# Graph neural network layers with relational edge passes, GCN and GAT

A Trainium2 kernel in raw Bass, and a series of changes to it. Each change is traced through the code, then its result is given.

`edge_pass` walks the sorted edges in `LOOPS` trips of `NB` = 4 batches, each batch holding `G` = 8 tiles handled as four pairs. GpSimd gathers node rows into `rows[b]`, the scalar engine stages indices and edge fields and scales the rows, and the vector engine builds the one-hot matrices `od` and `os`. For each pair the tensor engine first multiplies one-hots into `blk_ps`, then adds one-hot times rows into `sums`. The vector engine's `take` adds the `blk_ps` product to the preceding slot of `blk` times the `SAME` field and writes the sum into a slot of `blk`, which the sync engine stores to DRAM if `cells[k] < CELLS`. Counting semaphores order the work, among them `oh_ready`, `blk_mm` and `blk_taken` per pair or tile, `scaled`, `pe_done` and `blk_free` per batch.

## The inputs

The reference program's inputs, by name, type and shape:

~~~text
x: float32 [3125, 128]
src: int32 [100000]
dst: int32 [100000]
edge_type_32: int32 [100000]
edge_weight: float32 [100000]
edge_weight1: float32 [100000, 1]
L0_gnn_weight: float32 [128, 128]
L0_gnn_bias: float32 [128]
L0_gnn_u: float32 [128]
L1_gnn_weight: float32 [8, 128, 128]
L1_gnn_w_comp: float32 [32, 8]
L1_gnn_loop_weight: float32 [128, 128]
L1_gnn_h_bias: float32 [128]
L2_gnn_W: float32 [128, 128]
L2_gnn_bias: float32 [128]
L2_gnn_prelu_a: float32 [1]
L3_gnn_gcn_w: float32 [128, 128]
L3_gnn_gcn_b: float32 [128]
L3_gnn_gat_w: float32 [128, 256]
L3_gnn_att_src: float32 [2, 128]
L3_gnn_att_dst: float32 [2, 128]
L3_gnn_gat_b: float32 [128]
L3_gnn_ln_gamma: float32 [128]
L3_gnn_ln_beta: float32 [128]
~~~

## The kernel

This version passes the check below. Parts that the changes do not touch are left out, as marked.

~~~python
import concourse.bass as bass
from concourse import mybir
from contextlib import ExitStack
F32 = mybir.dt.float32
BF16 = mybir.dt.bfloat16
F16 = mybir.dt.float16
I32 = mybir.dt.int32
ALU = mybir.AluOpType
ACT = mybir.ActivationFunctionType
AX = mybir.AxisListType
P = 128
N = 3125
F = 128
E = 100000
R = 32
B = 8
NT = -(-N // P)
TAIL = N - (NT - 1) * P
W = 2 * P
NW = -(-N // W)
CELLS = NT * NW
CW = CELLS + (-CELLS) % 8
EP = 125
EC = E // EP
G = 8
KS = 4
T = -(-((E + CELLS * P) // P) // (4 * G)) * 4 * G
NR = 8
(S_LOC, D_LOC, W_SIG, W_RAW, W_REL, SRC, SRC_REL, DST, CELL, D_LO, D_HI, W_A, W_B, W_C, NF) = range(15)
SAME = DST
EPS = 1e-05
STOP = 9
VECS = ["L0_gnn_bias", "L1_gnn_h_bias", "L2_gnn_bias", "L3_gnn_gcn_b", "L3_gnn_gat_b", "L3_gnn_ln_gamma", "L3_gnn_ln_beta"]
(B0, B1, B2, B_GCN, B_GAT, GAMMA, BETA) = range(len(VECS))
NTAB = -(-T // P)
def linker(eng, sem, base=0):
    count = [0]
    def link(ins):
        count[0] += 1
        ins.then_inc(sem, 1)
        eng.wait_ge(sem, base + count[0])
        return count[0]
    return link
def bcast(ap, shape):
    return ap.broadcast_to(shape)
def layer_norm(nc, v, link, var_ready, std_ready, out, x, scratch, sq, st, relu=True, nth=1):
    full = [P, NT, F]
# ... lines 48 to 59 left out
def root_of_variance(nc, act, var_ready, std_ready, st, nth=1):
    act.wait_ge(var_ready, nth)
    nc.scalar.activation(st[:, 1, :], st[:, 1, :], ACT.Sqrt).then_inc(std_ready, 1)
def program(nc, A, out):
    with ExitStack() as ctx:
        ctx.enter_context(nc.allow_non_contiguous_dma(reason="small tables"))
        sb = lambda name, shape, dt, c=ctx: c.enter_context(nc.sbuf_tensor(name, shape, dt))
        ps = lambda name, shape, dt, c=ctx: c.enter_context(nc.psum_tensor(name, shape, dt))
        sem = lambda name: ctx.enter_context(nc.semaphore(name))
        dram = lambda name, shape, dt: nc.dram_tensor(name, shape, dt).ap()
        M = {}
# ... lines 71 to 85 left out
        D = {}
# ... lines 87 to 93 left out
        D["adj2"] = dram("adj2", [CELLS + 1, P, W], F32)
        D["rows"] = dram("rows", [4 * NT, P], F32)
        with ExitStack() as edges:
            M["edge"] = sb("edge", [EP, EC, NF], F32, edges)
            prepare(nc, A, M, D, edges, sem)
            sort_edges(nc, M, D, sem)
        with ExitStack() as passes:
# ... lines 101 to 107 left out
            if STOP == 0:
                return dump(nc, M, out, sem)
            relation_tables(nc, M, D, sem)
            edge_pass(nc, A, M, D, sem, 1)
        if STOP == 1:
            return dump(nc, M, out, sem)
        layer2(nc, A, M, D, sem)
        if STOP == 2:
            return dump(nc, M, out, sem)
        gcn(nc, A, M, D, sem)
        if STOP == 3:
            M["x"] = M["h"]
            return dump(nc, M, out, sem)
        gat(nc, A, M, D, out, sem)
def prepare(nc, A, M, D, outer, sem):
    with ExitStack() as ctx:
        sb = lambda name, shape, dt: ctx.enter_context(nc.sbuf_tensor(name, shape, dt))
        ps = lambda name, shape, dt: ctx.enter_context(nc.psum_tensor(name, shape, dt))
        edge, x, h = M["edge"], M["x"], M["h"]
        M["iota_cell"] = outer.enter_context(nc.sbuf_tensor("iota_cell", [P, CW], F16))
        M["tri"] = outer.enter_context(nc.sbuf_tensor("tri", [P, P], BF16))
        M["rest"] = outer.enter_context(nc.sbuf_tensor("rest", [P, P], BF16))
        M["base_row"] = outer.enter_context(nc.sbuf_tensor("base_row", [1, KS, CW], F32))
        M["blank"] = outer.enter_context(nc.sbuf_tensor("blank", [P, T, NR], F32))
# ... lines 132 to 198 left out
        def _(act):
            act.wait_ge(loaded, 80)
            nc.scalar.activation(edge[:, :, W_SIG], w0[:, :], ACT.Sigmoid).then_inc(sig_done, 1)
            nc.scalar.activation(edge[:, :, W_RAW], w0[:, :], ACT.Copy).then_inc(sig_done, 1)
            nc.scalar.activation(edge[:, :, W_REL], w1[:, :], ACT.Copy).then_inc(sig_done, 1)
            nc.scalar.activation(edge[:, :, SRC], src[:, :], ACT.Copy).then_inc(sig_done, 1)
            nc.scalar.activation(edge[:, :, DST], dst[:, :], ACT.Copy).then_inc(sig_done, 1)
            root_of_variance(nc, act, var_ready, std_ready, M["stats"])
        @block.vector
# ... lines 208 to 303 left out
def sort_edges(nc, M, D, sem):
    with ExitStack() as ctx:
        sb = lambda name, shape, dt: ctx.enter_context(nc.sbuf_tensor(name, shape, dt))
        ps = lambda name, shape, dt: ctx.enter_context(nc.psum_tensor(name, shape, dt))
        edge = M["edge"]
        NG = 4
        LOOPS = EC // (2 * G)
        stage = sb("stage", [EP, 2, G, NF], F32)
        oh = sb("oh_cell", [EP, NG, KS, CW], BF16)
        junk = sb("junk", [EP, KS, CW], BF16)
# ... lines 314 to 319 left out
        deg = ps("deg_ps", [P, 4, NT], F32)
        stage_ready, oh_ready, tri_done, sel_done = sem("stage_ready"), sem("oh_ready"), sem("tri_done"), sem("sel_done")
        pos_ready, deg_ready, deg_used, dve = sem("pos_ready"), sem("deg_ready"), sem("deg_used"), sem("sort_dve")
        sent = [sem(f"sent{b}") for b in range(2)]
# ... lines 324 to 326 left out
        def _(act):
            def stage_batch(i, b, first=False):
                if not first:
                    act.wait_ge(sent[b], i * (16 * G))
                    act.wait_ge(deg_used, i * 2 + (b + 1))
                nc.scalar.activation(stage[:, b, :, :], edge[:, bass.ds(i * (2 * G) + b * G, G), :],
                                     ACT.Copy).then_inc(stage_ready, 1)
            for b in range(2):
                stage_batch(0, b, first=True)
            with act.Fori(1, LOOPS) as i:
                for b in range(2):
                    stage_batch(i, b)
        @block.gpsimd
        def _(pool):
            with pool.Fori(0, LOOPS) as i:
                for b in range(2):
                    pool.wait_ge(pos_ready, i * 2 + (b + 1))
                    pool.sem_inc(batch_seen, 1)
                    for k in range(G):
                        nc.gpsimd.indirect_dma_start(D["records"][:, :],
                                                     bass.IndirectOffsetOnAxis(ap=pos[b][:, k:k + 1], axis=0),
                                                     stage[:, b, k, 0:NR], None).then_inc(sent[b], 16)
            for b in range(2):
                pool.wait_ge(sent[b], 16 * G * LOOPS)
        @block.vector
        def _(v):
            def one_hots(q):
                for k in range(KS):
                    last = nc.vector.tensor_scalar(oh[:, q, k, :], M["iota_cell"][0:EP, :],
                                                   stage[:, q // 2, (q % 2) * KS + k, CELL:CELL + 1], None, ALU.is_equal)
                last.then_inc(oh_ready, 1)
            nc.vector.memset(oh[:, NG - 1, :, :], 0.0).then_inc(sel_done, 1)
            with v.Fori(0, LOOPS) as i:
                for b in range(2):
                    v.wait_ge(stage_ready, i * 2 + (b + 1))
                    v.wait_ge(deg_used, i * 2 + (b + 1))
                    one = nc.vector.tensor_tensor(
                        ohw[:, b, :, 0, :], bcast(M["iota_w"][0:EP, 0:NT].unsqueeze(1), [EP, G, NT]),
                        bcast(stage[:, b, :, D_HI:D_HI + 1], [EP, G, NT]), ALU.is_equal)
                    one.then_inc(dve, 1)
                    for q in (2 * b, 2 * b + 1):
                        one_hots(q)
                    for k in range(G):
                        nc.vector.tensor_scalar(ohl[:, b, k, :], M["iota_w"][0:EP, 0:P], stage[:, b, k, D_LO:D_LO + 1],
                                                None, ALU.is_equal)
                    v.wait_ge(dve, i * 10 + (5 * b + 1))
                    for s in range(3):
                        last = nc.vector.tensor_tensor(ohw[:, b, :, 1 + s, :], ohw[:, b, :, 0, :],
                                                       bcast(stage[:, b, :, W_A + s:W_A + s + 1], [EP, G, NT]), ALU.mult)
                    last.then_inc(deg_ready, 1)
                    for q in (2 * b, 2 * b + 1):
                        v.wait_ge(tri_done, i * NG + (q + 1))
                        for k in range(KS):
                            last = nc.vector.tensor_tensor_reduce(
                                out=junk[:, k, :], in0=oh[:, q, k, :], in1=acc[k][:, :], scale=1.0, scalar=0.0,
                                op0=ALU.mult, op1=ALU.add, accum_out=lin[:, b, (q % 2) * KS + k:(q % 2) * KS + k + 1])
                        last.then_inc(sel_done, 1)
# ... lines 384 to 398 left out
        def _(pe):
# ... lines 400 to 403 left out
            with pe.Fori(0, LOOPS) as i:
                for q in range(NG):
                    pe.wait_ge(oh_ready, i * NG + (q + 1))
                    pe.wait_ge(sel_done, i * NG + (q + 1))
                    for k in range(KS):
# ... lines 409 to 420 left out
def dump(nc, M, out, sem):
    o = sem("dumped")
    with ExitStack() as ctx:
        block = ctx.enter_context(nc.Block())
        @block.sync
        def _(sp):
            sp.dma_start(out[0:(NT - 1) * P, :].rearrange("(t p) f -> p t f", p=P), M["x"][:, 0:NT - 1, :]).then_inc(o, 16)
            sp.dma_start(out[(NT - 1) * P:N, :], M["x"][0:TAIL, NT - 1, :]).then_inc(o, 16)
            sp.wait_ge(o, 32)
def spaces(nc, ctx, phase):
    def sb(name, shape, dt):
        return ctx.enter_context(nc.sbuf_tensor(f"{phase}_{name}", shape, dt))
    def ps(name, shape, dt):
        return ctx.enter_context(nc.psum_tensor(f"{phase}_{name}", shape, dt))
    return sb, ps
TB = 4
NTB = -(-NT // TB)
def transposes(nc, pe, h, ident, banks, done, copied):
    for m in range(NTB):
        if m >= 2:
            pe.wait_ge(copied, m - 1)
        for t in range(TB * m, min(TB * m + TB, NT)):
            last = nc.tensor.transpose(banks[m % 2][:, t % TB, :], h[:, t, :], ident)
        last.then_inc(done, 1)
def transposed_out(nc, act, hT, banks, done, copied):
    for m in range(NTB):
        n = min(TB, NT - TB * m)
        act.wait_ge(done, m + 1)
        nc.scalar.activation(hT[:, TB * m:TB * m + n, :], banks[m % 2][:, 0:n, :], ACT.Copy).then_inc(copied, 1)
def products(nc, pe, hT, weights, width, banks, done, taken):
    for t in range(NT):
        if t >= 2:
            pe.wait_ge(taken, t - 1)
        nc.tensor.matmul(banks[t % 2][:, 0:width], hT[:, t, :], weights, start=True, stop=True).then_inc(done, 1)
# ... lines 455 to 492 left out
        def _(pool):
            nc.gpsimd.iota(c_i[:, :, :], [[1, 3], [P, NTAB]], base=-1, channel_multiplier=1).then_inc(iota_done, 1)
        @block.scalar
        def _(act):
            act.wait_ge(root_in, 1)
            nc.scalar.activation(M["dinv"][:, :], M["dinv"][:, :], ACT.Sqrt).then_inc(root_out, 1)
            transposed_out(nc, act, M["hT"], tps, tr_done, tr_copied)
            for n in range(2):
                act.wait_ge(root_in, n + 2)
                nc.scalar.activation(sg[:, n:n + 1], small[:, 4 + n:5 + n], ACT.Sqrt).then_inc(root_out, 1)
# ... lines 503 to 543 left out
            link(nc.vector.tensor_scalar(cell[:, 1, :], cell[:, 1, :], 1.0, None, ALU.subtract))
            link(nc.vector.scalar_tensor_tensor(val[:, :], cell[:, 1, :], 1.0, cell[:, 2, :], ALU.add, ALU.is_equal))
            link(nc.vector.tensor_scalar(c_f[:, 2, :], c_f[:, 1, :], float(T - 1), None, ALU.not_equal))
            link(nc.vector.tensor_tensor(val[:, :], val[:, :], c_f[:, 2, :], ALU.mult))
            link(nc.vector.tensor_scalar(c_f[:, 0, :], cell[:, 1, :], -1.0, float(CELLS), ALU.mult, ALU.add))
            link(nc.vector.tensor_tensor(val[:, :], val[:, :], c_f[:, 0, :], ALU.mult))
            link(nc.vector.tensor_tensor(tab[:, 0, :], val[:, :], cell[:, 1, :], ALU.add))
            link(nc.vector.scalar_tensor_tensor(val[:, :], tile_of[:, :], -float(NW), cell[:, 1, :], ALU.mult, ALU.add))
            link(nc.vector.tensor_scalar(tab[:, 1, :], val[:, :], float(NW), float(W), ALU.add, ALU.mult))
            link(nc.vector.scalar_tensor_tensor(tab[:, 2, :], cell[:, 1, :], 1.0, cell[:, 0, :], ALU.add, ALU.is_equal))
            nc.vector.tensor_copy(val[:, 0:1], tile_of[:, 0:1]).then_inc(tab_ready, 1)
            for t in range(NT):
                v.wait_ge(pr_done, t + 1)
                nc.vector.tensor_scalar(M["nodes"][:, t, :], pps[t % 2][:, :], M["dinv"][:, t:t + 1], None,
                                        ALU.mult).then_inc(pr_taken, 1)
            v.wait_ge(tab_in, 48)
            v.wait_ge(rec_in, 16)
            link(nc.vector.tensor_copy(M["sorted"][:, :, SAME], same_i[:, :]))
        @block.tensor
        def _(pe):
            pe.wait_ge(w_in, 32)
            nc.tensor.transpose(wT_ps[:, :], wt[:, :], M["ident"][:, :]).then_inc(pe_step, 1)
            nc.tensor.matmul(small[:, 0:1], wt[:, :], u[:, :], start=True, stop=True).then_inc(pe_step, 1)
            transposes(nc, pe, M["h"], M["ident"][:, :], tps, tr_done, tr_copied)
            pe.wait_ge(dve_step, 1)
            nc.tensor.matmul(small[:, 4:5], M["ones"][:, :], sq2[:, 0:1], start=True, stop=True).then_inc(pe_step, 1)
            pe.wait_ge(dve_step, 2)
            nc.tensor.matmul(small[:, 1:2], wT[:, :], v0[:, 0:1], start=True, stop=True).then_inc(pe_step, 1)
            pe.wait_ge(dve_step, 3)
            nc.tensor.matmul(small[:, 5:6], M["ones"][:, :], sq2[:, 0:1], start=True, stop=True).then_inc(pe_step, 1)
            pe.wait_ge(dve_step, 4)
            pe.wait_ge(tr_copied, NTB)
            products(nc, pe, M["hT"], wt[:, :], F, pps, pr_done, pr_taken)
def edge_pass(nc, A, M, D, sem, layer):
    with ExitStack() as ctx:
        sb, ps = spaces(nc, ctx, f"pass{layer}")
        s = lambda name: sem(f"{name}_{layer}")
        table = D["nodes0"] if layer == 0 else D["nodes1"]
        blocks = D["count"] if layer == 0 else D["adj2"]
        index, weight = (SRC, W_SIG) if layer == 0 else (SRC_REL, W_REL)
        NB = 4
        LOOPS = T // (NB * G)
        stage = sb("stage", [P, NB, G, NR], F32)
        idx = [sb(f"idx{b}", [P, G], I32) for b in range(NB)]
        rows = [sb(f"rows{b}", [P, G, F], F32) for b in range(NB)]
        od = sb("one_dst", [P, 2, G, W], F32)
        os = sb("one_src", [P, 2, G, P], F32)
        PAIRS = G // 2
        FREE = 2 + G
        blk = sb("blk", [P, 2 * G, W], F32)
        xc, sq = M["hT"], M["nodes"]
        loop_w = sb("loop_w", [P, F], F32)
        sums = ps("sums", [P, 3584], F32)
        blk_ps = ps("blk_ps", [P, 2, W], F32)
        idx_ready, stage_ready, scaled, oh_ready, pe_done, blk_mm, blk_taken, blk_free, seen = (
            s(n) for n in ("idx_ready", "stage_ready", "scaled", "oh_ready", "pe_done", "blk_mm", "blk_taken",
                           "blk_free", "seen"))
        gathered, written = [s(f"gathered{b}") for b in range(NB)], s("written")
        dve, var_ready, std_ready, loop_in = (s(n) for n in ("dve", "var_ready", "std_ready", "loop_in"))
        block = ctx.enter_context(nc.Block())
        @block.scalar
        def _(act):
            def stage_index(i, b):
                nc.scalar.activation(idx[b % NB][:, :], M["sorted"][:, bass.ds(i * (NB * G) + b * G, G), index],
                                     ACT.Copy).then_inc(idx_ready, 1)
            def stage_fields(i, b):
                nc.scalar.activation(stage[:, b % NB, :, :], M["sorted"][:, bass.ds(i * (NB * G) + b * G, G), :],
                                     ACT.Copy).then_inc(stage_ready, 1)
            def body(i, last):
                for b in range(NB):
                    ahead = not (last and b >= NB - 2)
                    act.wait_ge(gathered[b], (i + 1) * (16 * G))
                    if not last:
                        stage_index(i, b + NB)
                    act.wait_ge(stage_ready, i * NB + (b + 1))
                    for k in range(G):
                        ins = nc.scalar.activation(rows[b][:, k, :], rows[b][:, k, :], ACT.Copy,
                                                   scale=stage[:, b, k, weight:weight + 1])
                    ins.then_inc(scaled, 1)
                    if ahead:
                        act.wait_ge(blk_taken, i * (NB * G) + (b * G + FREE - G))
                        stage_fields(i, b + 2)
            for b in range(NB):
                stage_index(0, b)
            for b in range(2):
                stage_fields(0, b)
            with act.Fori(0, LOOPS - 1) as i:
                body(i, False)
            body(LOOPS - 1, True)
            root_of_variance(nc, act, var_ready, std_ready, M["stats"])
        @block.gpsimd
        def _(pool):
            with pool.Fori(0, LOOPS) as i:
                for b in range(NB):
                    pool.wait_ge(idx_ready, i * NB + (b + 1))
                    pool.sem_inc(seen, 1)
                    pool.wait_ge(pe_done, i * NB + (b + 1))
                    pool.sem_inc(seen, 1)
                    for k in range(G):
                        nc.gpsimd.indirect_dma_start(rows[b][:, k, :], None, table[:, :],
                                                     bass.IndirectOffsetOnAxis(ap=idx[b][:, k:k + 1], axis=0)
                                                     ).then_inc(gathered[b], 16)
        @block.sync
        def _(sp):
            if layer == 1:
                sp.dma_start(loop_w[:, :], A["L1_gnn_loop_weight"][:, :]).then_inc(loop_in, 16)
            sp.sem_inc(blk_free, 2)
            with sp.Fori(0, LOOPS) as i:
                for b in range(NB):
                    cells = nc.values_load_multi_w_load_instructions(
                        M["cell_of"][0:1, bass.ds(i * (NB * G) + b * G, G)], engines=[mybir.EngineType.SP],
                        min_val=0, max_val=CELLS)[1]
                    for k in range(G):
                        sp.wait_ge(blk_taken, i * (NB * G) + (b * G + k + 1 + FREE))
                        sp.dma_start(blocks[bass.ds(cells[k], 1), :, :].rearrange("o p w -> p (o w)"),
                                     blk[:, (b % 2) * G + k, :], cond=cells[k] < CELLS).then_inc(written, 16)
                    sp.wait_ge(written, i * (NB * 16 * G) + (b + 1) * (16 * G))
                    sp.sem_inc(blk_free, 1)
        @block.vector
        def _(v):
            def one_hots(b, k):
                f = lambda n: stage[:, b % NB, k, n:n + 1]
                nc.vector.tensor_scalar(od[:, b % 2, k, :], M["iota_f"][:, :], f(D_LOC), None, ALU.is_equal)
                if layer == 0:
                    return nc.vector.tensor_scalar(os[:, b % 2, k, :], M["iota_f"][:, 0:P], f(S_LOC), None, ALU.is_equal)
                return nc.vector.tensor_scalar(os[:, b % 2, k, :], M["iota_f"][:, 0:P], f(S_LOC), f(W_RAW),
                                               ALU.is_equal, ALU.mult)
            def take(i, b, k):
                at = (b % 2) * G + k
                v.wait_ge(blk_taken, i * (NB * G) + (b * G + k + FREE))
                nc.vector.scalar_tensor_tensor(blk[:, at, :], blk[:, (at - 1) % (2 * G), :], stage[:, b, k, SAME:SAME + 1],
                                               blk_ps[:, k % 2, :], ALU.mult, ALU.add).then_inc(blk_taken, 1)
            def body(i, last):
                for b in range(NB):
                    v.wait_ge(blk_free, i * NB + (b + 1))
                    for j in range(PAIRS):
                        v.wait_ge(blk_mm, i * (NB * PAIRS) + (b * PAIRS + j + 1))
                        take(i, b, 2 * j)
                        take(i, b, 2 * j + 1)
                        if last and b == NB - 1:
                            continue
                        if j == 0:
                            v.wait_ge(stage_ready, i * NB + (b + 2))
                        one_hots(b + 1, 2 * j)
                        one_hots(b + 1, 2 * j + 1).then_inc(oh_ready, 1)
            nc.vector.memset(blk[:, :, :], 0.0).then_inc(blk_taken, FREE)
            v.wait_ge(stage_ready, 1)
            for j in range(PAIRS):
                one_hots(0, 2 * j)
                one_hots(0, 2 * j + 1).then_inc(oh_ready, 1)
            with v.Fori(0, LOOPS - 1) as i:
                body(i, False)
            body(LOOPS - 1, True)
            v.wait_ge(pe_done, NB + NB * LOOPS)
            link = linker(v, dve)
            agg = sums[:, 0:NT * F].rearrange("p (t f) -> p t f", f=F)
            full = [P, NT, F]
            x, h = M["x"][:, :, :], M["h"][:, :, :]
            bias = bcast(M["vec"][:, B0 if layer == 0 else B1, :].unsqueeze(1), full)
            if layer == 0:
                link(nc.vector.tensor_tensor(xc[:, :, :], agg, M["nodes"][:, :, :], ALU.add))
                link(nc.vector.tensor_tensor(xc[:, :, :], xc[:, :, :], bcast(M["dinv"][:, :].unsqueeze(2), full), ALU.mult))
                link(nc.vector.tensor_tensor(xc[:, :, :], xc[:, :, :], bias, ALU.add))
                link(nc.vector.tensor_tensor(x, xc[:, :, :], x, ALU.add))
            else:
                link(nc.vector.tensor_tensor(xc[:, :, :], agg, bias, ALU.add))
                link(nc.vector.scalar_tensor_tensor(x, xc[:, :, :], 0.0, x, ALU.max, ALU.add))
            layer_norm(nc, v, link, var_ready, std_ready, h, x, xc[:, :, :], sq[:, :, :], M["stats"])
        @block.tensor
        def _(pe):
            for n in range(7):
                last = nc.tensor.matmul(sums[:, 512 * n:512 * n + 512], M["zeros"][:, 0:P], M["zeros"][:, :],
                                        start=True, stop=True)
            last.then_inc(pe_done, NB)
            if layer == 1:
                pe.wait_ge(loop_in, 16)
                for t in range(NT):
                    nc.tensor.matmul(sums[:, t * F:(t + 1) * F], M["hT"][:, t, :], loop_w[:, :], start=False, stop=True,
                                     skip_group_check=True)
            with pe.Fori(0, LOOPS) as i:
                for b in range(NB):
                    offs = nc.values_load_multi_w_load_instructions(
                        M["offset_of"][0:1, bass.ds(i * (NB * G) + b * G, G)], engines=[mybir.EngineType.PE],
                        min_val=0, max_val=(NW - 1) * W)[1]
                    p = b % 2
                    for j in range(PAIRS):
                        pe.wait_ge(blk_taken, i * (NB * G) + (b * G + 2 * j + FREE))
                        pe.wait_ge(oh_ready, i * (NB * PAIRS) + (b * PAIRS + j + 1))
                        for k in (2 * j, 2 * j + 1):
                            if layer == 0:
                                ins = nc.tensor.matmul(blk_ps[:, k % 2, :], os[:, p, k, :], od[:, p, k, :],
                                                       start=True, stop=True)
                            else:
                                for half in range(2):
                                    ins = nc.tensor.matmul(blk_ps[:, k % 2, half * P:half * P + P],
                                                           od[:, p, k, half * P:half * P + P], os[:, p, k, :],
                                                           start=True, stop=True)
                        ins.then_inc(blk_mm, 1)
                        if j == 0:
                            pe.wait_ge(scaled, i * NB + (b + 1))
                        for k in (2 * j, 2 * j + 1):
                            for half in range(2):
                                ins = nc.tensor.matmul(sums[:, bass.ds(offs[k] + half * P, P)],
                                                       od[:, p, k, half * P:half * P + P], rows[b][:, k, :],
                                                       start=False, stop=True, skip_group_check=True)
                    ins.then_inc(pe_done, 1)
def relation_tables(nc, M, D, sem):
    with ExitStack() as ctx:
        sb, ps = spaces(nc, ctx, "rt")
        Q = R * F // 512
        y = sb("y", [P, 2, R * F], F32)
        tps = [ps(f"tps{n}", [P, TB, P], F32) for n in range(2)]
        yps = [ps(f"yps{n}", [P, 512], F32) for n in range(6)]
        tr_done, tr_copied, mm, taken_a, taken_v, stored = (
            sem(f"rt_{n}") for n in ("tr_done", "tr_copied", "mm", "taken_a", "taken_v", "stored"))
        wrel = M["wrel"][:, :, :].rearrange("p r f -> p (r f)")
        out_rows = D["nodes1"].rearrange("(t p r) f -> t p (r f)", p=P, r=R)
        block = ctx.enter_context(nc.Block())
        stores = [sem(f"rt_store{b}") for b in range(2)]
        @block.tensor
        def _(pe):
            transposes(nc, pe, M["h"], M["ident"][:, :], tps, tr_done, tr_copied)
            pe.wait_ge(tr_copied, NTB)
            for n in range(NT * Q):
                if n >= 6:
                    pe.wait_ge(taken_v if n % 2 else taken_a, (n - 6) // 2 + 1)
                nc.tensor.matmul(yps[n % 6][:, :], M["hT"][:, n // Q, :], wrel[:, (n % Q) * 512:(n % Q) * 512 + 512],
                                 start=True, stop=True).then_inc(mm, 1)
        def take(eng, copy, parity, taken):
            for t in range(NT):
                if t >= 2:
                    eng.wait_ge(stores[t % 2], 16 * (t // 2))
                for q in range(parity, Q, 2):
                    n = Q * t + q
                    eng.wait_ge(mm, n + 1)
                    copy(y[:, t % 2, q * 512:q * 512 + 512], yps[n % 6][:, :]).then_inc(taken, 1)
        @block.scalar
        def _(act):
            transposed_out(nc, act, M["hT"], tps, tr_done, tr_copied)
            take(act, lambda o, i: nc.scalar.activation(o, i, ACT.Copy), 0, taken_a)
        @block.vector
        def _(v):
            take(v, nc.vector.tensor_copy, 1, taken_v)
        @block.sync
        def _(sp):
            for t in range(NT):
                sp.wait_ge(taken_a, (t + 1) * Q // 2)
                sp.wait_ge(taken_v, (t + 1) * Q // 2)
                sp.dma_start(out_rows[t], y[:, t % 2, :]).then_inc(stores[t % 2], 16)
            for b in range(2):
                sp.wait_ge(stores[b], 16 * ((NT + 1 - b) // 2))
def layer2(nc, A, M, D, sem):
    with ExitStack() as ctx:
# ... lines 797 to 813 left out
        def _(sp):
            sp.dma_start(w[:, :], A["L2_gnn_W"][:, :]).then_inc(w_in, 16)
            for t in range(2):
                sp.dma_start(adj[t][:, :, :], cells[t]).then_inc(in_[t], 16)
            with sp.Fori(0, NT // 2 - 1) as i:
                for b in range(2):
                    sp.wait_ge(summed, i * 2 + (b + 1))
                    sp.dma_start(adj[b][:, :, :],
                                 cells[bass.ds(i * 2 + (b + 2), 1)].rearrange("t p c w -> p (t c) w")).then_inc(in_[b], 16)
            sp.wait_ge(summed, NT - 2)
            sp.dma_start(adj[0][:, :, :], cells[NT - 1]).then_inc(in_[0], 16)
            sp.wait_ge(in_[0], 16 * (NT // 2 + 1))
        @block.scalar
        def _(act):
            act.wait_ge(wT_done, 1)
            nc.scalar.activation(wT[:, :], wT_ps[:, :], ACT.Copy).then_inc(wT_copied, 1)
            transposed_out(nc, act, M["hT"], tps, tr_done, tr_copied)
            root_of_variance(nc, act, var_ready, std_ready, M["stats"])
# ... lines 832 to 862 left out
            def tile_sum(b):
                for n in range(2 * NW):
                    last = nc.tensor.matmul(aps[b][:, :], adj[b][:, n // 2, (n % 2) * P:(n % 2) * P + P], tab[:, n, :],
                                            start=(n == 0), stop=(n == 2 * NW - 1))
                last.then_inc(summed, 1)
# ... lines 868 to 897 left out
        def _(sp):
            sp.dma_start(w[:, :], A["L3_gnn_gcn_w"][:, :]).then_inc(w_in, 16)
            for g in range(2):
                sp.dma_start(cnt[g][:, :, :], cells[g]).then_inc(in_[g], 16)
            with sp.Fori(0, NW // 2 - 1) as i:
                for b in range(2):
                    sp.wait_ge(summed, i * 2 + (b + 1))
                    sp.dma_start(cnt[b][:, :, :], cells[bass.ds(i * 2 + (b + 2), 1)].rearrange("c p t w -> p (c t) w")).then_inc(in_[b], 16)
            sp.wait_ge(summed, NW - 2)
            sp.dma_start(cnt[0][:, :, :], cells[NW - 1]).then_inc(in_[0], 16)
            sp.wait_ge(in_[0], 16 * (NW // 2 + 1))
        @block.scalar
        def _(act):
            act.wait_ge(root_in, 1)
            nc.scalar.activation(dinv[:, :], dinv[:, :], ACT.Sqrt).then_inc(root_out, 1)
            transposed_out(nc, act, M["hT"], tps, tr_done, tr_copied)
            root_of_variance(nc, act, var_ready, std_ready, M["stats"])
            act.wait_ge(sig, 1)
            nc.scalar.activation(sq[:, :, :], xc[:, :, :], ACT.Sigmoid).then_inc(sig, 1)
# ... lines 917 to 952 left out
            def window_sum(b):
                for h in range(2):
                    for t in range(NT):
                        last = nc.tensor.matmul(aps[b][h][:, :], cnt[b][:, t, h * P:h * P + P], tab[:, t, :],
                                                start=(t == 0), stop=(t == NT - 1))
                last.then_inc(summed, 1)
# ... lines 959 to 969 left out
def gat(nc, A, M, D, out, sem):
    with ExitStack() as ctx:
        sb, ps = spaces(nc, ctx, "gat")
        s = lambda n: sem(f"gat_{n}")
        H = 2
        AW = H * F + 2 * H
# ... lines 976 to 985 left out
        diag = sb("diag", [P, 2, 2, H, P], F32)
        rows = sb("rows", [P, 2, H, W], F32)
        t2, z, ex, pm = (sb(n, [P, 2, H, W], F32) for n in ("t2", "z", "ex", "pm"))
        junk = [t[:, :, :, :].rearrange("p b h w -> p (b h w)").bitcast(BF16).rearrange("p (n c) -> p n c", n=2 * H)
# ... lines 990 to 1007 left out
        tb16 = [t[:, :].bitcast(BF16).rearrange("p (h c) -> p h c", h=2) for t in tps]
        seen = s("seen")
        block = ctx.enter_context(nc.Block())
        @block.sync
        def _(sp):
# ... lines 1013 to 1018 left out
            sp.wait_ge(at_copied, 1)
            sp.dma_start(D["rows"][0:H * NT, :], arow_s[:, :]).then_inc(row_out, 16)
            sp.wait_ge(row_out, 16)
            sp.dma_start(arow[:, :, :].rearrange("p h n -> p (h n)"),
                         D["rows"][0:H * NT, :].rearrange("a n -> (a n)").partition_broadcast(P)).then_inc(row_in, 16)
            with sp.Fori(0, NW // 2 - 1) as i:
                for b in range(2):
# ... lines 1026 to 1034 left out
        def _(act):
            transposed_out(nc, act, M["hT"], [t[:, :].rearrange("p (t c) -> p t c", t=TB) for t in tps], tr_done, tr_copied)
            for t in range(NT):
                act.wait_ge(pr_done, t + 1)
                nc.scalar.activation(haug[:, t, :, 0:F], aps[t % 2][:, 0:H * F].rearrange("p (h f) -> p h f", h=H), ACT.Copy)
                nc.scalar.activation(acol[:, :, t], aps[t % 2][:, H * F:AW], ACT.Copy).then_inc(pr_taken, 1)
            act.wait_ge(at_done, 1)
            nc.scalar.activation(arow_s[:, :], rps[0][0:H * NT, 0, 0:P], ACT.Copy).then_inc(at_copied, 1)
            act.wait_ge(wv, 3)
            def window(g, b, nh):
                n = nh * P
                act.wait_ge(rows_mm, g + 1)
                for q in range(2):
                    ins = nc.scalar.activation(rows[:, q, :, 0:n], rps[q][:, :, 0:n], ACT.Copy)
                ins.then_inc(rows_ready, 1)
                act.wait_ge(rows_ready, g + 1)
                def slope(t):
                    if t >= 2:
                        act.wait_ge(z_done, g * NT + (t - 1))
                    for h in range(H):
                        ins = nc.scalar.activation(t2[:, t % 2, h, 0:n], rows[:, 1, h, 0:n], ACT.Identity,
                                                   bias=acol5[:, t, h:h + 1])
                    ins.then_inc(t2_done, 1)
# ... lines 1058 to 1073 left out
        def _(v):
# ... lines 1075 to 1086 left out
            def window(g, b, nh, base):
                step = [0]
                def order(ins):
                    step[0] += 1
                    ins.then_inc(chain, 1)
                    v.wait_ge(chain, base + step[0])
# ... lines 1093 to 1100 left out
                for k in range(NTB):
                    tiles = min(TB, NT - TB * k)
                    v.wait_ge(pt_done, g * NTB + (k + 1))
                    v.sem_inc(seen, 1)
                    for h in range(nh):
                        for a in range(H):
                            ins = nc.vector.tensor_tensor_reduce(
                                out=junk[k % 2][:, h * H + a, 0:tiles * P], in0=tb16[k % 2][:, h, 0:tiles * P],
                                in1=arow[:, a, TB * P * k:TB * P * k + tiles * P], scale=1.0, scalar=-3e38,
                                op0=ALU.add, op1=ALU.max, accum_out=mx[:, h, a, k:k + 1])
                    ins.then_inc(pt_taken, 1)
# ... lines 1112 to 1124 left out
                def leaky(t):
                    v.wait_ge(t2_done, g * NT + (t + 1))
                    if t >= 2:
                        v.wait_ge(ex_done, g * NT + (t - 1))
                    for a in range(H):
                        ins = nc.vector.scalar_tensor_tensor(z[:, t % 2, a, 0:n], rows[:, 0, a, 0:n], acol[:, a, t:t + 1],
                                                             t2[:, t % 2, a, 0:n], ALU.add, ALU.max)
                    ins.then_inc(z_done, 1)
# ... lines 1133 to 1168 left out
        def _(pe):
# ... lines 1170 to 1179 left out
            def window(g, b, nh):
# ... lines 1181 to 1197 left out
                for t in range(NT):
                    pe.wait_ge(pm_done, g * NT + (t + 1))
                    for h in range(nh):
                        for a in range(H):
                            ins = nc.tensor.matmul(ops[h][:, a, :], pm[:, t % 2, a, h * P:(h + 1) * P], haug[:, t, a, :],
                                                   start=(t == 0 and a == 0), stop=True, skip_group_check=True)
                    ins.then_inc(mm_done, 1)
            with pe.Fori(0, NW // 2) as i:
# ... lines 1206 to 1208 left out
NAMES = ['x', 'src', 'dst', 'edge_type_32', 'edge_weight', 'edge_weight1', 'L0_gnn_weight', 'L0_gnn_bias', 'L0_gnn_u',
# ... lines 1210 to 1212 left out
def kernel(**inputs):
# ... lines 1214 to 1218 left out
    for name in NAMES:
        a = _np.ascontiguousarray(inputs[name])
        arrays["in_" + name] = a
        args[name] = nc.dram_tensor("in_" + name, a.shape, mybir.dt.from_np(a.dtype), kind="ExternalInput").ap()
    out = nc.dram_tensor("out_0", (N, F), F32, kind="ExternalOutput").ap()
    program(nc, args, out)
    r = _run(nc, [arrays], core_ids=[0])
    return r.results[0]["out_0"]
~~~

## The check

Each version is built for the chip and then run in the instruction-level simulator with its race detector on. The run must end, and the outputs must be finite and agree with the reference within bounds. A version can fail by a data race (a PSUM bank conflict among them), a semaphore race, a deadlock, NaN or inf, wrong values, a read of memory that it has not written, or a refusal by the build. The simulator fills memory that was never written with NaN and refuses most reads of bytes that still belong to an earlier tile.

## Change 1, to the kernel above

~~~diff
--- before.py
+++ after.py
@@ -591,12 +591,13 @@
         PAIRS = G // 2
         FREE = 2 + G
         blk = sb("blk", [P, 2 * G, W], F32)
+        pair = sb("pair", [P, 2, 2, W], F32)
         xc, sq = M["hT"], M["nodes"]
         loop_w = sb("loop_w", [P, F], F32)
         sums = ps("sums", [P, 3584], F32)
         blk_ps = ps("blk_ps", [P, 2, W], F32)
-        idx_ready, stage_ready, scaled, oh_ready, pe_done, blk_mm, blk_taken, blk_free, seen = (
-            s(n) for n in ("idx_ready", "stage_ready", "scaled", "oh_ready", "pe_done", "blk_mm", "blk_taken",
+        idx_ready, stage_ready, scaled, oh_ready, pe_done, blk_mm, pair_out, blk_taken, blk_free, seen = (
+            s(n) for n in ("idx_ready", "stage_ready", "scaled", "oh_ready", "pe_done", "blk_mm", "pair_out", "blk_taken",
                            "blk_free", "seen"))
         gathered, written = [s(f"gathered{b}") for b in range(NB)], s("written")
         dve, var_ready, std_ready, loop_in = (s(n) for n in ("dve", "var_ready", "std_ready", "loop_in"))
@@ -609,24 +610,36 @@
             def stage_fields(i, b):
                 nc.scalar.activation(stage[:, b % NB, :, :], M["sorted"][:, bass.ds(i * (NB * G) + b * G, G), :],
                                      ACT.Copy).then_inc(stage_ready, 1)
+            def scale(b, k):
+                return nc.scalar.activation(rows[b % NB][:, k, :], rows[b % NB][:, k, :], ACT.Copy,
+                                            scale=stage[:, b % NB, k, weight:weight + 1])
             def body(i, last):
                 for b in range(NB):
-                    ahead = not (last and b >= NB - 2)
-                    act.wait_ge(gathered[b], (i + 1) * (16 * G))
                     if not last:
                         stage_index(i, b + NB)
-                    act.wait_ge(stage_ready, i * NB + (b + 1))
-                    for k in range(G):
-                        ins = nc.scalar.activation(rows[b][:, k, :], rows[b][:, k, :], ACT.Copy,
-                                                   scale=stage[:, b, k, weight:weight + 1])
-                    ins.then_inc(scaled, 1)
-                    if ahead:
-                        act.wait_ge(blk_taken, i * (NB * G) + (b * G + FREE - G))
-                        stage_fields(i, b + 2)
+                    for j in range(PAIRS):
+                        pairs = i * (NB * PAIRS) + (b * PAIRS + j)
+                        act.wait_ge(blk_mm, pairs + 1)
+                        act.wait_ge(blk_taken, i * (NB * G) + (b * G + 2 * j + FREE - 2))
+                        nc.scalar.activation(pair[:, j % 2, :, :], blk_ps[:, :, :], ACT.Copy).then_inc(pair_out, 1)
+                        if not (last and b == NB - 1):
+                            if j == 0:
+                                act.wait_ge(gathered[(b + 1) % NB], (i + (b + 1) // NB + 1) * (16 * G))
+                                act.wait_ge(stage_ready, i * NB + (b + 2))
+                            scale(b + 1, 2 * j)
+                            scale(b + 1, 2 * j + 1).then_inc(scaled, 1)
+                        if j == 1 and not (last and b >= NB - 2):
+                            stage_fields(i, b + 2)
+            act.sem_inc(pair_out, 1)
             for b in range(NB):
                 stage_index(0, b)
             for b in range(2):
                 stage_fields(0, b)
+            act.wait_ge(gathered[0], 16 * G)
+            act.wait_ge(stage_ready, 1)
+            for j in range(PAIRS):
+                scale(0, 2 * j)
+                scale(0, 2 * j + 1).then_inc(scaled, 1)
             with act.Fori(0, LOOPS - 1) as i:
                 body(i, False)
             body(LOOPS - 1, True)
@@ -672,12 +685,12 @@
                 at = (b % 2) * G + k
                 v.wait_ge(blk_taken, i * (NB * G) + (b * G + k + FREE))
                 nc.vector.scalar_tensor_tensor(blk[:, at, :], blk[:, (at - 1) % (2 * G), :], stage[:, b, k, SAME:SAME + 1],
-                                               blk_ps[:, k % 2, :], ALU.mult, ALU.add).then_inc(blk_taken, 1)
+                                               pair[:, k // 2 % 2, k % 2, :], ALU.mult, ALU.add).then_inc(blk_taken, 1)
             def body(i, last):
                 for b in range(NB):
                     v.wait_ge(blk_free, i * NB + (b + 1))
                     for j in range(PAIRS):
-                        v.wait_ge(blk_mm, i * (NB * PAIRS) + (b * PAIRS + j + 1))
+                        v.wait_ge(pair_out, i * (NB * PAIRS) + (b * PAIRS + j + 2))
                         take(i, b, 2 * j)
                         take(i, b, 2 * j + 1)
                         if last and b == NB - 1:
~~~

The change has the scalar engine copy each `blk_ps` pair into a new SBUF buffer `pair` for `take` to read, and scales `rows` pair by pair, one batch ahead. Two things are to be checked: whether `pair` is refilled only after `take` has read its earlier contents, and whether the tensor engine's wait on `scaled` covers every slice of `rows[b]` that its `sums` matmuls read.

Let g count pairs over the pass and B batches. `PAIRS` is 4, so `j % 2` equals g % 2, and a half of `pair` was last filled for pair g-2. `blk_taken` starts at `FREE` = 10 and rises once per `take`. Before copy g the scalar engine waits for 2g + 8, which is 2g - 2 takes, so pairs up to g-2 have been read. Ahead of the takes of pair g the vector engine waits for `pair_out` at g + 2, and with the starting increment that is copy g. Refills are ordered.

`scaled` now rises four times per batch, while the tensor engine asks only for B + 1 at `j == 0`. In batch 0 that covers slices 0 and 1, all that its first pair reads. The rest hangs on the `blk_taken` wait of 2g + 10: the takes of pair g-1 are done, hence copy g-1. ScalarE's queue is strict FIFO (the Trainium skill, "PSUM — Partial Sum Buffer"). A first pair follows copy 3 of batch B-1, queued after slices 0 to 5 of batch B were scaled. A later pair follows copy 0 of B, queued after all eight.

Verdict: it passes the check.

Result: the version passed the check.

## Change 2, on top of change 1

~~~diff
--- before.py
+++ after.py
@@ -740,7 +740,7 @@
                         min_val=0, max_val=(NW - 1) * W)[1]
                     p = b % 2
                     for j in range(PAIRS):
-                        pe.wait_ge(blk_taken, i * (NB * G) + (b * G + 2 * j + FREE))
+                        pe.wait_ge(pair_out, i * (NB * PAIRS) + (b * PAIRS + j + 1))
                         pe.wait_ge(oh_ready, i * (NB * PAIRS) + (b * PAIRS + j + 1))
                         for k in (2 * j, 2 * j + 1):
                             if layer == 0:
@@ -752,8 +752,7 @@
                                                            od[:, p, k, half * P:half * P + P], os[:, p, k, :],
                                                            start=True, stop=True)
                         ins.then_inc(blk_mm, 1)
-                        if j == 0:
-                            pe.wait_ge(scaled, i * NB + (b + 1))
+                        pe.wait_ge(scaled, i * (NB * PAIRS) + (b * PAIRS + j + 1))
                         for k in (2 * j, 2 * j + 1):
                             for half in range(2):
                                 ins = nc.tensor.matmul(sums[:, bass.ds(offs[k] + half * P, P)],
~~~

The change makes the tensor engine wait on `pair_out` instead of `blk_taken` before it writes `blk_ps`, and on `scaled` once per pair instead of once per batch. Two things are to be checked: whether the `pair_out` count reached means the previous pair has left `blk_ps`, and whether the `scaled` count reached means both `rows[b]` slices of the pair are scaled.

`act.sem_inc(pair_out, 1)` starts the count at 1 and each copy adds 1. For pair g, counted over the pass, the tensor engine waits for g + 1, so copies 0 to g-1 are complete. Those copies are the only reads of `blk_ps`, because `take` reads `pair`. The previous pair has therefore left the bank. `pair` itself does not need the dropped wait: the scalar engine asks for `blk_taken` at 2g + 8, takes of pairs up to g-2, before it refills a half.

`scaled` gets four increments for batch 0 ahead of the loop, then one per `(b, j)` for pair j of batch b+1. Increment g + 1 therefore belongs to pair g and is attached to its second slice, with the first slice ahead of it in the scalar engine's strict FIFO queue. The tensor engine waits for exactly g + 1 before reading `rows[b][:, k, :]` for that pair. The wait can be met, since the scaling of pair g stands right behind copy g-4, or ahead of the loop, and copy g-1 has already finished. Both slices are scaled.

Verdict: it passes the check.

Result: the version passed the check.

## Change 3, on top of change 2

~~~diff
--- before.py
+++ after.py
@@ -740,7 +740,7 @@
                         min_val=0, max_val=(NW - 1) * W)[1]
                     p = b % 2
                     for j in range(PAIRS):
-                        pe.wait_ge(pair_out, i * (NB * PAIRS) + (b * PAIRS + j + 1))
+                        pe.wait_ge(blk_taken, i * (NB * G) + (b * G + 2 * j + FREE))
                         pe.wait_ge(oh_ready, i * (NB * PAIRS) + (b * PAIRS + j + 1))
                         for k in (2 * j, 2 * j + 1):
                             if layer == 0:
~~~

The change makes the tensor engine wait on `blk_taken` instead of `pair_out` before it writes the next pair into `blk_ps`. Two things are to be checked: whether that `blk_taken` count implies that the scalar engine's copy of `blk_ps` into `pair` has finished, and whether the waits among tensor, scalar, vector and sync engines on `blk_taken`, `blk_mm`, `pair_out` and `blk_free` can always be met.

`blk_taken` starts at `FREE` = 10 and rises once per `take`. For pair g, counted over the pass, the tensor engine waits for 2g + 10, so both takes of pair g-1 have finished. They were issued only after `v.wait_ge(pair_out, i * (NB * PAIRS) + (b * PAIRS + j + 2))`, which for pair g-1 asks for g + 1: the starting 1 plus copies 0 to g-1. The count thus implies that `blk_ps` was copied out.

For pair g of batch B, the matmuls need the takes of pair g-1 and one-hots built beside pair g-4 or ahead of the loop. Copy g needs `blk_mm` at g + 1 and `blk_taken` at 2g + 8, takes up to g-2. The takes of g need copy g and `blk_free` at B + 1. That starts at 2, so it needs the stores of batch B-2, whose last wait, 8(B-2) + 18, is met by that batch's own eight takes. The `scaled` wait needs a scaling queued behind copy g-4 or ahead of the loop, and the gather it scales needs `pe_done` of batch B-4 at most. Every wait points to earlier work, so no circle closes.

Verdict: it passes the check.

Result: the version passed the check.

## Change 4, on top of change 2

~~~diff
--- before.py
+++ after.py
@@ -685,7 +685,7 @@
                 at = (b % 2) * G + k
                 v.wait_ge(blk_taken, i * (NB * G) + (b * G + k + FREE))
                 nc.vector.scalar_tensor_tensor(blk[:, at, :], blk[:, (at - 1) % (2 * G), :], stage[:, b, k, SAME:SAME + 1],
-                                               pair[:, k // 2 % 2, k % 2, :], ALU.mult, ALU.add).then_inc(blk_taken, 1)
+                                               blk_ps[:, k % 2, :], ALU.mult, ALU.add).then_inc(blk_taken, 1)
             def body(i, last):
                 for b in range(NB):
                     v.wait_ge(blk_free, i * NB + (b + 1))
~~~

The change makes `take` read its addend from `blk_ps` instead of from the scalar engine's copy in `pair`, leaving all waits in place. Two things are to be checked: whether the vector engine's reads of `blk_ps` stay apart from the scalar engine's reads of that bank, and whether the tensor engine's wait on `pair_out` keeps the next pair's matmuls out of `blk_ps` until `take` has read it.

`blk_ps` holds 2 x 256 fp32 values per partition, 2048 bytes, one bank. The vector engine waits for `pair_out` at g + 2, so its takes of pair g follow copy g. Copy g+1 waits for `blk_taken` at 2g + 10, which is 2g takes and leaves out those of pair g. These two reads of the bank are unordered, but copy g+1 also waits for `blk_mm` at g + 2, so the tensor engine's writes of pair g+1 come before it.

Those writes wait for `pair_out` at g + 2 and for `oh_ready`. Take g = 0: the vector engine built all four pairs of one-hots ahead of its loop, so `oh_ready` is met. Copy 0 raises `pair_out` from 1 to 2, and this one increment releases both `take(i, b, 2 * j)` on pair 0 and the matmuls of pair 1. The tensor engine no longer waits on `blk_taken`, so no line holds it until the takes are done. By the Trainium skill, "PSUM — Partial Sum Buffer", two engines in one bank and quadrant collide. The vector reads race with the tensor engine's writes.

Verdict: it fails with a data race.

Result: the version failed with a data race.

~~~text
PsumBankConflict: PSUM bank conflict (core 0): DVE READ(pass0_blk_ps) and the earlier PE WRITE(pass0_blk_ps) both use PSUM bank 7, partitions 0-31, and nothing orders them: the earlier instruction is PE instruction #3280 and engine DVE is only synchronized with PE instructions through #3274. Two engines may not access one 2048-byte PSUM bank within the same 32-partition quadrant at the same time, reads included and whether or not their bytes overlap (here partitions 0-127 on PE and 0-127 on DVE): the bank is one single-ported RAM per partition and the hardware does not arbitrate. On trn2 the NEFF runs to completion and NRT reports TRAINIUM_NC_ERROR_TYPE_PSUM_COLLISION (NRT_EXEC_COMPLETED_WITH_ERR, code 1004), a colliding read can return corrupted data and a colliding Activation or DVE write is mostly dropped; measured for every pairing of a PE write, an Activation read or write and a DVE read or write in one block, clean across quadrants and across banks. Order the two with a semaphore wait, or put them on different banks. (neuron-cc's scheduler fences such pairs, in a pass concourse does not run; Tile serializes the accesses to each PSUM bank.)
[cut]
~~~

## Change 5, on top of change 1

~~~diff
--- before.py
+++ after.py
@@ -740,7 +740,7 @@
                         min_val=0, max_val=(NW - 1) * W)[1]
                     p = b % 2
                     for j in range(PAIRS):
-                        pe.wait_ge(blk_taken, i * (NB * G) + (b * G + 2 * j + FREE))
+                        pe.wait_ge(pair_out, i * (NB * PAIRS) + (b * PAIRS + j + 1))
                         pe.wait_ge(oh_ready, i * (NB * PAIRS) + (b * PAIRS + j + 1))
                         for k in (2 * j, 2 * j + 1):
                             if layer == 0:
~~~

The change makes the tensor engine wait on `pair_out` instead of `blk_taken` before it writes the next pair into `blk_ps`. Two things are to be checked: whether the wait on `scaled` at `j == 0` guarantees that all of `rows[b]` is scaled before the `sums` matmuls read it, and whether the `pair_out` count reached means the previous pair has been copied out of `blk_ps`.

`scaled` rises once per pair, four times per batch, while the tensor engine asks only for B + 1 at `j == 0` of batch B. In batch 0 that is one increment, slices 0 and 1, exactly what its first pair reads. Everything else rests on `pair_out`: for pair g, counted over the pass, the wait of g + 1 includes the starting 1, so copy g-1 is done. The scalar engine issues copy j of batch B-1 and then the scaling of pair j of batch B, and its queue is strict FIFO (the Trainium skill, "PSUM — Partial Sum Buffer"). A first pair of batch B follows copy 3 of B-1, queued behind slices 0 to 5 of B. A later pair follows copy 0 of B, queued behind all eight. Every slice is scaled before it is read.

The same arithmetic answers for `blk_ps`. Each copy reads both halves, `blk_ps[:, :, :]`, and attaches its own increment, so g + 1 means copies 0 to g-1 have completed. `take` reads `pair` and not `blk_ps`, so no other reader of the bank is left.

Verdict: it passes the check.

Result: the version passed the check.

## Change 6, on top of change 2

~~~diff
--- before.py
+++ after.py
@@ -690,7 +690,7 @@
                 for b in range(NB):
                     v.wait_ge(blk_free, i * NB + (b + 1))
                     for j in range(PAIRS):
-                        v.wait_ge(pair_out, i * (NB * PAIRS) + (b * PAIRS + j + 2))
+                        v.wait_ge(blk_mm, i * (NB * PAIRS) + (b * PAIRS + j + 1))
                         take(i, b, 2 * j)
                         take(i, b, 2 * j + 1)
                         if last and b == NB - 1:
~~~

The change makes the vector engine wait on `blk_mm` instead of `pair_out` before the two `take` calls of each pair, which still read `pair`. Two things are to be checked: whether the scalar engine's copy into `pair` is complete when `take` reads it, and whether `one_hots` still writes `od` and `os` only after the matmuls that read their earlier contents.

`pair` is written only by the scalar engine's `nc.scalar.activation(pair[:, j % 2, :, :], blk_ps[:, :, :], ACT.Copy).then_inc(pair_out, 1)`, and that copy waits for `blk_mm` at g + 1 for pair g. The vector engine now waits for the same `blk_mm` count before `take` reads `pair[:, k // 2 % 2, k % 2, :]`. Its other waits ahead of a pair's first `take` are `stage_ready`, which for pair 0 asks only for the first staged batch, `blk_free`, which starts at 2, and `blk_taken` at 2g + 10, which counts only its own takes and the memset.

For pair 0, `blk_mm` at 1 therefore releases the take, whether or not the copy has run. The scalar engine first has to pass `act.wait_ge(gathered[0], 16 * G)`, eight scalings and one `stage_index`, none of which the first `blk_ps` matmuls need. No line puts the copy before the take.

`one_hots(b + 1, 2 * j)` stays safe: its slot was last read by batch B-1, and matmuls complete in program order, so `blk_mm` for batch B comes after those reads. The first take, however, reads bytes of `pair` that nothing in this pass has written.

Verdict: it reads memory that it has not written, or goes out of bounds.

Result: the version read memory that it had not written, or went out of bounds.

~~~text
RuntimeError: Attempt to read data for sbuf tensor pass0_pair (id: 91) accessed memory that's potentially conflicting with
  - w_bf (line 124, 
~~~
